# A change to a kernel

A Trainium2 kernel in Tile for eight cores. Each change is traced through the code before it is run; then its result is given, and at the end why.

## The inputs

From the reference program:

~~~python
kernel_name = 'mk_decoder_postln_d1_seqx_r4_336016'
~~~

The reference program's inputs, by name, type and shape, before any split over the cores:

~~~text
x: bfloat16 [16, 256, 512]
ctx_512: bfloat16 [16, 256, 128]
L0_attn_Wq: bfloat16 [3, 512, 512]
L0_attn_Wk: bfloat16 [3, 512, 512]
L0_attn_Wv: bfloat16 [3, 512, 512]
L0_attn_fc_w: bfloat16 [512, 512]
L0_attn_fc_b: bfloat16 [512]
L0_xattn_Wq: bfloat16 [512, 512]
L0_xattn_Wkv_expand: bfloat16 [1024, 128]
L0_xattn_Wout: bfloat16 [512, 512]
L0_ffn_gate_w: bfloat16 [64, 512]
L0_ffn_w_gate: bfloat16 [64, 512, 352]
L0_ffn_w_up: bfloat16 [64, 512, 352]
L0_ffn_w_down: bfloat16 [64, 352, 512]
L0_ffn_sh_gate: bfloat16 [704, 512]
L0_ffn_sh_up: bfloat16 [704, 512]
L0_ffn_sh_down: bfloat16 [512, 704]
~~~

## The kernel

This version passes the check below. Parts that the changes do not touch are left out, as marked.

~~~python
import numpy as np
import concourse.bass as bass
import concourse.tile as tile
from concourse import mybir
from concourse.kernels.custom_comms import mesh
BF = mybir.dt.bfloat16
F16 = mybir.dt.float16
F32 = mybir.dt.float32
U32 = mybir.dt.uint32
ALU = mybir.AluOpType
ACT = mybir.ActivationFunctionType
AX = mybir.AxisListType
RG = [list(range(8))]
CORES = ("core_a", "core_b", "hbm")
H, F, FSH, NE, CAP = 512, 352, 704, 64, 128
def input_shard_spec():
    return {
        "L0_attn_Wq": (None, None, CORES),
        "L0_ffn_w_gate": (CORES, None, None),
        "L0_ffn_w_up": (CORES, None, None),
        "L0_ffn_w_down": (CORES, None, None),
    }
def kernel(tc, ins, outs):
    with tc.sbuf_pool(name="sb", bufs=1) as sb, tc.psum_pool(name="pp", bufs=1) as pp:
        Kern(tc, ins, outs[0], sb, pp).run()
def drain(gen):
    for _ in gen:
        pass
class Kern:
    def __init__(self, tc, ins, out, sb, pp):
        self.tc, self.nc, self.ins, self.out, self.sb, self.pp = tc, tc.nc, ins, out, sb, pp
        nc = tc.nc
        self.V, self.S, self.G, self.T = nc.vector, nc.scalar, nc.gpsimd, nc.tensor
        self.ev = 0
        self.debt = 0.0
        self.ew = {}
        self.filler = iter(())
    def t(self, name, shape, dt, bufs=1, tag=None):
        kw = {} if tag is None else {"tag": tag}
        return self.sb.tile(shape, dt, name=name, bufs=bufs, **kw)
    def k2(self, name, shape, dt):
        return self.t(name, shape, dt, 9, "K2")
    def w4(self, name, shape, dt=BF):
        return self.t(name, shape, dt, 4, "W4")
    def m8(self, name, shape, dt=BF):
        return self.t(name, shape, dt, 4, "M8")
    def big(self, name, shape, dt=BF):
        return self.t(name, shape, dt, 3, "BIG")
    def bank(self):
        return self.pp.tile([128, 512], F32, name="mm", bufs=4)
    def bank2(self):
        return self.pp.tile([128, 2, 512], F32, name="s", bufs=2)
    def main(self, gen):
        for _, slack in gen:
            self.debt += slack
            while self.debt > 0:
                c = next(self.filler, None)
                if c is None:
                    self.debt = 0.0
                    break
                self.debt -= c[0]
    def copy(self, out_, in_):
        self.ev += 1
        if self.ev % 5 in (1, 3):
            self.V.tensor_copy(out=out_, in_=in_)
        else:
            self.S.copy(out=out_, in_=in_)
    def transpose_to(self, dst, blocks):
        dt = blocks[0].dtype
        tp = self.pp.tile([128, 1024], dt, name="tp", bufs=4, tag="mm")
        o = 0
        for s in blocks:
            n, m = s.shape[0], s.shape[1]
            self.T.transpose(tp[0:m, o:o + n], s, (self.ident16 if dt == F16 else self.ident)[0:n, 0:n])
            o += n
        src = tp[0:m, 0:o]
        if len(dst.shape) == 3:
            src = src.rearrange("p (a b) -> p a b", a=dst.shape[1])
        self.copy(dst, src)
    def weight_T(self, dst, nat, nrt=4, nct=4):
        for ct in range(0, nct, 2):
            blocks = [nat[:, rt, c * 128:(c + 1) * 128] for c in (ct, ct + 1) for rt in range(nrt)]
            self.transpose_to(dst[:, ct:ct + 2, :], blocks)
            yield 0.55, 0
    def layernorm(self, src, dst):
        V, G = self.V, self.G
        st = self.t("st", [128, 6], F32, 2)
        V.bn_stats(out=st[:], in_=src)
        mv = self.t("mv", [128, 2], F32, 2)
        V.bn_aggr(out=mv[:], in_=st[:])
        r = self.t("rs", [128, 1], F32, 2)
        G.tensor_scalar(out=r[:], in0=mv[:, 1:2], scalar1=1e-5, scalar2=None, op0=ALU.add)
        G.tensor_tensor(out=r[:], in0=r[:], in1=self.mhalf[:], op=ALU.pow)
        V.tensor_scalar(out=dst, in0=src, scalar1=mv[:, 0:1], scalar2=r[:], op0=ALU.subtract, op1=ALU.mult)
    def run(self):
        nc, tc = self.nc, self.tc
        self.pid = nc.partition_id()
        self.x2all = [nc.dram_tensor(f"x2_all{b}", [2048, H], F16) for b in range(2)]
        self.ytab = [nc.dram_tensor(f"y_tab{b}", [2048 + 128, H], BF) for b in range(2)]
        self.x1, self.x1T, self.x2h, self.x2T, self.wms, self.y = {}, {}, {}, {}, {}, {}
        self.first_loads()
        self.consts()
        drain(self.products())
        drain(self.prep())
        for h in range(3):
            drain(self.scores(0, h))
        self.filler = self.second_half()
        self.zero_table(0)
        ET = mybir.EngineType
        with tc.manual_schedule(engines={ET.PE, ET.Activation, ET.DVE, ET.Pool}):
            self.main(self.attn_out(0))
            self.main(self.xattn(0))
            self.main(self.route(0))
            while not self.ew:
                next(self.filler)
            self.main(self.experts(0))
            drain(self.filler)
            drain(self.final(0, True))
        with tc.If(self.more > 0):
            self.zero_table(1)
            drain(self.route(1))
            drain(self.experts(1))
            drain(self.final(1, True))
    def second_half(self):
        for h in range(3):
            yield from self.scores(1, h)
        yield from self.attn_out(1)
        yield from self.shared_prep()
        self.ew = {e: self.load_expert(e) for e in range(8)}
        yield from self.shared(0)
        yield from self.xattn(1)
        yield from self.shared(1)
        yield from self.final(1, False)
    def zero_table(self, b):
        self.nc.sync.dma_start(out=self.ytab[b][:, :].rearrange("(a p) e -> p a e", p=128), in_=self.zero[:].unsqueeze(1).broadcast_to([128, 17, 512]))
    def consts(self):
        sb, V, G = self.sb, self.V, self.G
        def mk(name, shape, dt, fill):
            x = self.t(name, shape, dt)
            G.memset(x[:], fill)
            return x
        def asel(x, pattern, op, fill, base, cm):
            G.affine_select(out=x[:], in_=x[:], pattern=pattern, compare_op=op, fill=fill, base=base, channel_multiplier=cm)
        self.ident = mk("ident", [128, 128], BF, 1.0)
        asel(self.ident, [[1, 128]], ALU.is_equal, 0.0, 0, -1)
        self.ident16 = self.t("ident16", [128, 128], F16)
        G.tensor_copy(out=self.ident16[:], in_=self.ident[:])
        self.mhalf = mk("mhalf", [128, 1], F32, -0.5)
        self.ones1 = mk("ones1", [1, 128], BF, 1.0)
        self.maskneg = mk("maskneg", [128, 128], F32, 0.0)
        asel(self.maskneg, [[-1, 128]], ALU.is_ge, -1.0e30, 0, 1)
        self.sel = mk("sel", [128, 4, 128], F16, 0.0)
        for i in range(4):
            asel(self.sel, [[1, 4], [0, 128]], ALU.not_equal, 1.0, 32 * i, -1)
        self.triu = mk("triu", [128, 128], BF, 1.0)
        asel(self.triu, [[1, 128]], ALU.is_ge, 0.0, 0, -1)
        self.bsu = mk("bsu", [128, 8, 16], BF, 1.0)
        asel(self.bsu, [[16, 8], [1, 16]], ALU.is_gt, 0.0, 0, -1)
        asel(self.bsu, [[-16, 8], [0, 16]], ALU.is_ge, 0.0, 0, 1)
        self.onesq = mk("onesq", [128, 128], BF, 1.0)
        zero = mk("zero", [128, 512], BF, 0.0)
        def iota(name, n, base, cm, step=1):
            x = self.t(name, [128, n], F32)
            G.iota(x[:], pattern=[[step, n]], base=base, channel_multiplier=cm, allow_small_or_imprecise_dtypes=True)
            return x
        self.iota_c = iota("iota_c", 128, 0, 0)
        self.iota_p = iota("iota_p", 1, 0, 1)
        self.iota_p1 = iota("iota_p1", 1, 1, 1)
        self.dump = iota("dump", 1, 2048, 1)
        memb = mk("memb", [128, 8], F32, 1.0)
        asel(memb, [[-16, 8]], ALU.is_ge, 0.0, 0, 1)
        asel(memb, [[16, 8]], ALU.is_ge, 0.0, 15, -1)
        gb = self.t("gb", [128, 8], F32)
        G.iota(gb[:], pattern=[[-2048, 8]], base=0, channel_multiplier=128, allow_small_or_imprecise_dtypes=True)
        self.gbX = self.t("gbX", [128, 8], BF)
        V.tensor_tensor(out=self.gbX[:], in0=gb[:], in1=memb[:], op=ALU.mult)
        self.par = self.t("par", [128, 2], F32)
        V.tensor_reduce(out=self.par[:], in_=memb[:].rearrange("p (a b) -> p b a", b=2), axis=AX.X, op=ALU.add)
        self.lim = self.t("lim", [128, 2], F32)
        V.tensor_scalar(out=self.lim[:], in0=self.par[:], scalar1=200.0, scalar2=None, op0=ALU.mult)
        self.zero = zero
    def first_loads(self):
        nc, ins, pid = self.nc, self.ins, self.pid
        self.xn = self.t("xn", [128, 2, 2, 512], BF)
        self.Wk = self.big("Wk", [128, 3, 4, 512])
        self.Wqs = self.t("Wqs", [128, 3, 4, 2, 64], BF, tag="hsh")
        for j in range(2):
            for h in range(3):
                (nc.sync if j == 0 else nc.scalar).dma_start(out=self.Wqs[:, h, :, j, :], in_=ins["L0_attn_Wq"][h, :, :].rearrange("(k p) e -> p k e", p=128))
        for h in range(3):
            for j, eng in ((0, nc.sync), (2, nc.scalar)):
                eng.dma_start(out=self.Wk[:, h, j:j + 2, :], in_=ins["L0_attn_Wk"][h, j * 128:(j + 2) * 128, :].rearrange("(k p) e -> p k e", p=128))
            if h == 0:
                for b in range(2):
                    nc.sync.dma_start(out=self.xn[:, b, :, :], in_=ins["x"][bass.ds(pid + 8 * b, 1), :, :].rearrange("o (q p) e -> p (o q) e", p=128))
        self.fcb = self.t("fcb", [1, 512], BF)
        nc.scalar.dma_start(out=self.fcb[:], in_=ins["L0_attn_fc_b"][:].unsqueeze(0))
    def nat(self, src, kt, cols, eng=None):
        w = self.w4("nat", [128, 4, 512])
        ap = w[:].rearrange("p a b -> p (a b)")[:, 0:kt * cols].rearrange("p (a b) -> p a b", a=kt)
        (eng or self.nc.sync).dma_start(out=ap, in_=src.rearrange("(k p) e -> p k e", p=128))
        return ap
    def products(self):
        T, V, S = self.T, self.V, self.S
        self.M = []
        for h in range(3):
            mh = self.k2("mh", [128, 512], BF)
            p = self.bank()
            for k in range(4):
                T.matmul(p[:], self.Wqs[:, h, k, :, :].rearrange("p a e -> p (a e)"), self.Wk[:, h, k, :], start=k == 0, stop=k == 3)
            S.copy(out=mh[:], in_=p[:])
            V.tensor_tensor(out=mh[64:128, :], in0=p[64:128, :], in1=mh[64:128, :], op=ALU.subtract)
            m = self.m8("M", [128, 8, 512])
            mesh.tile_mesh_allgather_device(self.tc, m[:], mh[:], "R p f -> S p R f", replica_groups=RG)
            self.M.append(m)
            yield 1.05, 0
        self.xd = self.m8("xd", [128, 8, 512])
        self.xT = self.t("xT", [128, 4, 512], BF)
        for et in range(0, 4, 2):
            self.transpose_to(self.xT[:, et:et + 2, :], [self.xn[:, b, q, e * 128:(e + 1) * 128] for e in (et, et + 1) for b in range(2) for q in range(2)])
        for r in range(8):
            lo = (r % 2) * 64
            for j in range(2):
                self.copy(self.xd[64 * j:64 * j + 64, r, :], self.xT[lo:lo + 64, r // 2, :])
        self.pT = self.t("pT", [128, 12, 256], F16)
        self.rz = self.t("rz", [128, 12], F32)
    def scores(self, b, h):
        T, V, S, xT = self.T, self.V, self.S, self.xT
        sc = 1.0 / float(np.sqrt(512.0))
        cb = slice(b * 256, (b + 1) * 256)
        yhi, ylo = self.k2("yhi", [128, 4, 256], BF), self.k2("ylo", [128, 4, 256], BF)
        for e2 in range(0, 4, 2):
            p = self.bank()
            for j in range(2):
                c = slice((e2 + j) * 128, (e2 + j + 1) * 128)
                for r in range(8):
                    T.matmul(p[:, j * 256:(j + 1) * 256], self.M[h][:, r, c], self.xd[:, r, cb], start=r == 0, stop=r == 7)
            pv = p[:].rearrange("p (a b) -> p a b", a=2)
            S.copy(out=yhi[:, e2:e2 + 2, :], in_=pv)
            V.tensor_tensor(out=ylo[:, e2:e2 + 2, :], in0=pv, in1=yhi[:, e2:e2 + 2, :], op=ALU.subtract)
            yield 2.1, 0
        p = self.bank()
        for mt in range(2):
            i = 0
            for k in range(4):
                for y in (yhi, ylo):
                    T.matmul(p[:, mt * 256:(mt + 1) * 256], xT[:, k, b * 256 + mt * 128:b * 256 + (mt + 1) * 128], y[:, k, :], start=i == 0, stop=i == 7)
                    i += 1
        idx = (b * 3 + h) * 2
        mx = self.t("mx", [128, 2], F32, 2)
        V.tensor_reduce(out=mx[:], in_=p[:].rearrange("p (m n) -> p m n", m=2), axis=AX.X, op=ALU.max)
        ng = self.t("ng", [128, 2], F32, 2)
        V.tensor_scalar(out=ng[:], in0=mx[:], scalar1=-sc, scalar2=None, op0=ALU.mult)
        z = self.t("zz", [128, 2], F32, 2)
        for mt in range(2):
            S.activation(out=self.pT[:, idx + mt, :], in_=p[:, mt * 256:(mt + 1) * 256], func=ACT.Exp, bias=ng[:, mt:mt + 1], scale=sc, accum_out=z[:, mt:mt + 1])
        z3 = self.t("z3", [128, 2], F32, 2)
        V.tensor_scalar(out=z3[:], in0=z[:], scalar1=3.0, scalar2=None, op0=ALU.mult)
        V.reciprocal(out=self.rz[:, idx:idx + 2], in_=z3[:])
        yield 2.1, 0
    def prep(self):
        nc, ins, pid, T, G = self.nc, self.ins, self.pid, self.T, self.G
        wvn = self.big("wvn", [128, 3, 4, 512])
        for h in range(3):
            nc.scalar.dma_start(out=wvn[:, h, :, :], in_=ins["L0_attn_Wv"][h, :, :].rearrange("(k p) e -> p k e", p=128))
        self.wvT = self.big("wvT", [128, 3, 4, 512])
        for h in range(3):
            yield from self.weight_T(self.wvT[:, h, :, :], wvn[:, h, :, :])
        self.fcT = self.t("fcT", [128, 4, 512], BF)
        yield from self.weight_T(self.fcT, self.nat(ins["L0_attn_fc_w"][:, :], 4, 512))
        wkvT = self.k2("wkvT", [128, 1024], BF)
        n = self.nat(ins["L0_xattn_Wkv_expand"][:, :], 8, 128)
        self.transpose_to(wkvT[:], [n[:, k, :] for k in range(8)])
        cT = self.k2("cT", [128, 512], BF)
        cn = self.k2("cn", [128, 2, 2, 128], BF)
        for b in range(2):
            nc.sync.dma_start(out=cn[:, b, :, :], in_=ins["ctx_512"][bass.ds(pid + 8 * b, 1), :, :].rearrange("o (q p) e -> p (o q) e", p=128))
        self.transpose_to(cT[:], [cn[:, b, q, :] for b in range(2) for q in range(2)])
        self.kT = self.t("kT", [128, 4, 512], F16)
        self.va = self.t("va", [128, 4, 16, 33], F16)
        G.memset(self.va[:], 1.0)
        yield 0.8, 0
        for ot in range(4):
            p = self.bank()
            T.matmul(p[:], wkvT[:, ot * 128:(ot + 1) * 128], cT[:], start=True, stop=True)
            self.copy(self.kT[:, ot, :], p[:])
            p = self.bank()
            T.matmul(p[:], cT[:, ot * 128:(ot + 1) * 128], wkvT[:, 512:1024], start=True, stop=True)
            self.copy(self.va[:, ot, :, 0:32], p[:].rearrange("p (h d) -> p h d", h=16))
            yield 0.5, 0
        self.wqxT = self.t("wqxT", [128, 4, 512], BF)
        yield from self.weight_T(self.wqxT, self.nat(ins["L0_xattn_Wq"][:, :], 4, 512))
        self.woT = self.t("woT", [128, 4, 512], BF)
        yield from self.weight_T(self.woT, self.nat(ins["L0_xattn_Wout"][:, :], 4, 512))
        self.gwT = self.t("gwT", [128, 4, 64], BF)
        gwn = self.k2("gwn", [64, 512], BF)
        nc.sync.dma_start(out=gwn[:], in_=ins["L0_ffn_gate_w"][:, :])
        self.transpose_to(self.gwT[:].rearrange("p a b -> p (a b)"), [gwn[:, ct * 128:(ct + 1) * 128] for ct in range(4)])
        yield 0.3, 0
    def shared_prep(self):
        nc, ins = self.nc, self.ins
        self.sgT = self.t("sgT", [128, 4, 704], BF)
        self.suT = self.t("suT", [128, 4, 704], BF)
        self.sdT = self.t("sdT", [128, 6, 512], BF)
        tail = self.k2("shtail", [64, 2, 512], BF)
        for j, (src, dst) in enumerate(((ins["L0_ffn_sh_gate"], self.sgT), (ins["L0_ffn_sh_up"], self.suT))):
            a = self.nat(src[0:512, :], 4, 512)
            b2 = self.nat(src[512:640, :], 1, 512)
            nc.sync.dma_start(out=tail[:, j, :], in_=src[640:704, :])
            for ct in range(4):
                c = slice(ct * 128, (ct + 1) * 128)
                self.transpose_to(dst[:, ct, :], [a[:, k, c] for k in range(4)] + [b2[:, 0, c], tail[:, j, c]])
                yield 0.45, 0
        sd = ins["L0_ffn_sh_down"]
        a = self.nat(sd[:, 0:512], 4, 512)
        b2 = self.nat(sd[:, 512:704], 4, 192)
        for ft in range(0, 4, 2):
            self.transpose_to(self.sdT[:, ft:ft + 2, :], [a[:, k, f * 128:(f + 1) * 128] for f in (ft, ft + 1) for k in range(4)])
            yield 0.55, 0
        self.transpose_to(self.sdT[:, 4, :], [b2[:, k, 0:128] for k in range(4)])
        self.transpose_to(self.sdT[0:64, 5, :], [b2[:, k, 128:192] for k in range(4)])
        yield 0.55, 0
    def load_expert(self, e):
        nc, ins = self.nc, self.ins
        full = self.m8("ew", [128, 8 * F + 3 * 512])
        w = full[:, 0:8 * F].rearrange("p (a k f) -> p a k f", a=2, k=4)
        wd = full[:, 8 * F:8 * F + 3 * 512].rearrange("p (k f) -> p k f", k=3)
        for j, n in enumerate(("w_gate", "w_up")):
            nc.sync.dma_start(out=w[:, j, :, :], in_=ins["L0_ffn_" + n][e, :, :].rearrange("(k p) f -> p k f", p=128))
        nc.sync.dma_start(out=wd[:, 0:2, :], in_=ins["L0_ffn_w_down"][e, 0:256, :].rearrange("(k p) f -> p k f", p=128))
        nc.sync.dma_start(out=wd[0:96, 2, :], in_=ins["L0_ffn_w_down"][e, 256:352, :])
        return w, wd
    def attn_out(self, b):
        T, V, S, G = self.T, self.V, self.S, self.G
        v2 = self.big("v2", [128, 2, 6, 512])
        vhi, vlo = v2[:, 0, :, :], v2[:, 1, :, :]
        for h in range(3):
            for mt in range(2):
                idx, j = (b * 3 + h) * 2 + mt, h * 2 + mt
                p = self.bank()
                for k in range(4):
                    T.matmul(p[:], self.xT[:, k, b * 256 + mt * 128:b * 256 + (mt + 1) * 128], self.wvT[:, h, k, :], start=k == 0, stop=k == 3)
                S.activation(out=vhi[:, j, :], in_=p[:], func=ACT.Copy, scale=self.rz[:, idx:idx + 1])
                V.scalar_tensor_tensor(out=vlo[:, j, :], in0=p[:], scalar=self.rz[:, idx:idx + 1], in1=vhi[:, j, :], op0=ALU.mult, op1=ALU.subtract)
                yield 1.05, 0
        ahi = self.k2("ahi", [128, 4, 256], BF)
        alo = self.k2("alo", [128, 4, 256], BF)
        for dt in range(0, 4, 2):
            p = self.bank()
            for jj in range(2):
                i = 0
                for j in range(6):
                    for v in (vhi, vlo):
                        T.matmul(p[:, jj * 256:(jj + 1) * 256], v[:, j, (dt + jj) * 128:(dt + jj + 1) * 128], self.pT[:, b * 6 + j, :], start=i == 0, stop=i == 11)
                        i += 1
            pv = p[:].rearrange("p (a b) -> p a b", a=2)
            S.copy(out=ahi[:, dt:dt + 2, :], in_=pv)
            V.tensor_tensor(out=alo[:, dt:dt + 2, :], in0=pv, in1=ahi[:, dt:dt + 2, :], op=ALU.subtract)
            yield 3.1, 0
        x1 = self.x1[b] = self.t("x1", [128, 2, 512], F32, bufs=2)
        x1b = self.k2("x1b", [128, 2, 512], F16)
        x1T = self.x1T[b] = self.k2("x1T", [128, 4, 256], F16)
        for q in range(2):
            p = self.bank()
            T.matmul(p[:], self.ident[:], self.xn[:, b, q, :], start=True, stop=False)
            T.matmul(p[:], self.ones1[:], self.fcb[:], start=False, stop=False)
            i = 0
            for k in range(4):
                for a in (ahi, alo):
                    T.matmul(p[:], a[:, k, q * 128:(q + 1) * 128], self.fcT[:, k, :], start=False, stop=i == 7)
                    i += 1
            self.layernorm(p[:], x1[:, q, :])
            G.tensor_copy(out=x1b[:, q, :], in_=x1[:, q, :])
            yield 2.6, 0.5 + 2.5 * q
        self.transpose_to(x1T[:], [x1b[:, q, et * 128:(et + 1) * 128] for et in range(4) for q in range(2)])
        yield 0.55, 1
    def xattn(self, b):
        T, V, S, G = self.T, self.V, self.S, self.G
        sc2 = 1.0 / float(np.sqrt(32.0))
        kT, va, x1T, x1 = self.kT, self.va, self.x1T[b], self.x1[b]
        kc = b * 256
        qT = self.k2("qT", [128, 4, 256], F16)
        for ot in range(0, 4, 2):
            p = self.bank()
            for o in (ot, ot + 1):
                for k in range(4):
                    T.matmul(p[:, (o - ot) * 256:(o - ot + 1) * 256], self.wqxT[:, k, o * 128:(o + 1) * 128], x1T[:, k, :], start=k == 0, stop=k == 3)
            self.copy(qT[:, ot:ot + 2, :], p[:].rearrange("p (a b) -> p a b", a=2))
            yield 1.05, 0.3
        nmx = self.t("nmx", [128, 2, 4, 32], F16, 2)
        G.memset(nmx[:], 0.0)
        for hg in range(4):
            for ip in range(2):
                s = self.bank2()
                for j in range(2):
                    r = slice(32 * (2 * ip + j), 32 * (2 * ip + j) + 32)
                    T.matmul(s[:, j, 0:128], qT[r, hg, 0:128], kT[r, hg, kc:kc + 128], start=True, stop=True)
                    T.matmul(s[:, j, 128:384], qT[r, hg, 128:256], kT[r, hg, kc:kc + 256], start=True, stop=True)
                for lo in (0, 256):
                    V.tensor_tensor(out=s[:, :, lo:lo + 128], in0=s[:, :, lo:lo + 128], in1=self.maskneg[:].unsqueeze(1).broadcast_to([128, 2, 128]), op=ALU.add)
                mx = self.t("mx2", [128, 2, 2], F32, 2)
                V.tensor_reduce(out=mx[:, 0, :], in_=s[:, :, 0:128], axis=AX.X, op=ALU.max)
                V.tensor_reduce(out=mx[:, 1, :], in_=s[:, :, 128:384], axis=AX.X, op=ALU.max)
                V.tensor_scalar(out=nmx[:, :, 2 * ip:2 * ip + 2, hg], in0=mx[:], scalar1=-1.0, scalar2=None, op0=ALU.mult)
                yield 1.6, 1.4
        nmT = self.t("nmT", [128, 2, 128], F16, 2)
        self.transpose_to(nmT[:].rearrange("p a b -> p (a b)"), [nmx[:, q, :, :].rearrange("p a b -> p (a b)") for q in range(2)])
        nmb = nmT[:].rearrange("p a q -> p (a q)")
        P = self.big("P", [128, 4, 4, 384], F16)
# ... lines 410 to 425 left out
        for hh in range(2):
            for q in range(2):
                ob = self.bank()
                o = ob[:, 0:264].rearrange("p (a d) -> p a d", a=8)
                for j in range(8):
                    hd = hh * 8 + j
                    hg, i = hd // 4, hd % 4
                    if q == 0:
                        T.matmul(o[:, j, :], P[:, hg, i, 0:128], va[:, 2 * b, hd, :], start=True, stop=True)
                    else:
                        T.matmul(o[:, j, :], P[:, hg, i, 128:256], va[:, 2 * b, hd, :], start=True, stop=False)
                        T.matmul(o[:, j, :], P[:, hg, i, 256:384], va[:, 2 * b + 1, hd, :], start=False, stop=True)
                rzx = self.t("rzx", [128, 8, 1], F32, 2)
                V.reciprocal(out=rzx[:], in_=o[:, :, 32:33])
                V.tensor_tensor(out=o_sb[:, q, hh * 256:(hh + 1) * 256].rearrange("p (a d) -> p a d", a=8), in0=o[:, :, 0:32], in1=rzx[:].broadcast_to([128, 8, 32]), op=ALU.mult)
                yield 0.8, 0.5
        oT = self.k2("oT", [128, 4, 256], F16)
        self.transpose_to(oT[:], [o_sb[:, q, et * 128:(et + 1) * 128] for et in range(4) for q in range(2)])
        yield 0.55, 1
        x2h = self.x2h[b] = self.k2("x2h", [128, 2, 512], F16)
        x2l = self.k2("x2l", [128, 2, 512], F16)
        for q in range(2):
            p = self.bank()
            for k in range(4):
                T.matmul(p[:], oT[:, k, q * 128:(q + 1) * 128], self.woT[:, k, :], start=k == 0, stop=k == 3)
            V.tensor_tensor(out=x1[:, q, :], in0=p[:], in1=x1[:, q, :], op=ALU.add)
            self.layernorm(x1[:, q, :], x1[:, q, :])
            S.copy(out=x2h[:, q, :], in_=x1[:, q, :])
            V.tensor_tensor(out=x2l[:, q, :], in0=x1[:, q, :], in1=x2h[:, q, :], op=ALU.subtract)
            yield 1.5, 1 + 2 * q
        x2T = self.x2T[b] = self.t("x2T", [128, 4, 256], F16, bufs=2)
        x2lT = self.k2("x2lT", [128, 4, 256], F16)
        self.transpose_to(x2T[:], [x2h[:, q, et * 128:(et + 1) * 128] for et in range(4) for q in range(2)])
        self.transpose_to(x2lT[:], [x2l[:, q, et * 128:(et + 1) * 128] for et in range(4) for q in range(2)])
        yield 1.1, 0.8
        wms = self.wms[b] = self.t("wms", [128, 2, 64], BF, 2)
        for n in range(2):
            p = self.bank()
            i = 0
            for k in range(4):
                for xx in (x2T, x2lT):
                    T.matmul(p[:, 0:64], xx[:, k, n * 128:(n + 1) * 128], self.gwT[:, k, :], start=i == 0, stop=i == 7)
                    i += 1
            lg = self.t("lg", [128, 64], F32, 2)
            V.tensor_copy(out=lg[:], in_=p[:, 0:64])
            m8 = self.t("m8", [128, 8], F32, 2)
            V.max(out=m8[:], in_=lg[:])
            nm = self.t("nm", [128, 1], F32, 2)
# ... lines 474 to 485 left out
    def route(self, b):
        T, V, S, G, tc = self.T, self.V, self.S, self.G, self.tc
# ... lines 488 to 492 left out
        V.tensor_copy(out=wo[:].rearrange("p e g -> p g e"), in_=wma[:].rearrange("p r (q e) -> p (r q) e", q=2)[:, :, bass.ds(self.nc.vector.partition_id() * 8, 8)])
        wflat = wo[:].rearrange("p e g -> p (e g)")
        msk = self.t("msk", [128, 128], BF)
        V.tensor_scalar(out=msk[:], in0=wflat, scalar1=0.0, scalar2=None, op0=ALU.is_ge)
        wr = self.t("wr", [128, 128], BF)
        V.tensor_scalar(out=wr[:], in0=wflat, scalar1=0.0, scalar2=None, op0=ALU.max)
# ... lines 499 to 503 left out
        V.tensor_copy(out=tot[:], in_=p[:, 127:128])
        T.matmul(p[:, 384:385], self.bsu[:].rearrange("p a b -> p (a b)"), tot[:], start=True, stop=True)
        cnt = self.t("cnt", [128, 8], F32, 2)
        V.tensor_reduce(out=cnt[:], in_=p[:, 256:384].rearrange("p (e g) -> p e g", e=8), axis=AX.X, op=ALU.add)
        oex = self.t("oex", [128, 1], F32)
        V.tensor_copy(out=oex[:], in_=p[:, 384:385])
        oin = self.t("oin", [128, 1], F32)
        V.tensor_tensor(out=oin[:], in0=oex[:], in1=tot[:], op=ALU.add)
# ... lines 512 to 517 left out
        A = self.t("A", [128, 128], F32)
        V.tensor_scalar(out=A[:], in0=self.iota_c[:], scalar1=oex[:], scalar2=None, op0=ALU.is_ge)
        oh = self.t("oh", [128, 128], BF)
        V.scalar_tensor_tensor(out=oh[:], in0=self.iota_c[:], scalar=oin[:], in1=A[:], op0=ALU.is_lt, op1=ALU.mult)
# ... lines 522 to 524 left out
        V.tensor_copy(out=base[:], in_=pb[:, 0:8])
# ... lines 526 to 543 left out
        V.tensor_tensor(out=idf[:], in0=tl[:], in1=base[:], op=ALU.add)
        vld = self.t("vld", [128, 8], F32)
        V.tensor_scalar(out=vld[:], in0=cnt[:], scalar1=self.iota_p[:], scalar2=None, op0=ALU.is_gt)
# ... lines 547 to 553 left out
        V.tensor_scalar(out=dm[:], in0=idf[:], scalar1=self.dump[:], scalar2=None, op0=ALU.subtract)
        V.tensor_tensor(out=dm[:], in0=dm[:], in1=vld[:], op=ALU.mult)
        V.tensor_scalar(out=dm[:], in0=dm[:], scalar1=self.dump[:], scalar2=None, op0=ALU.add)
        ids_s = self.t("ids_s", [128, 8], U32, 2)
        ids_g = self.t("ids_g", [128, 8], U32, 2)
        V.tensor_copy(out=ids_s[:], in_=dm[:])
        V.tensor_scalar(out=idf[:], in0=idf[:], scalar1=2047.0, scalar2=None, op0=ALU.min)
        V.tensor_copy(out=ids_g[:], in_=idf[:])
# ... lines 562 to 565 left out
    def remaining(self, wma):
        T, V, nc = self.T, self.V, self.nc
        am = self.k2("am", [128, 1024], BF)
        V.tensor_scalar(out=am[:], in0=wma[:].rearrange("p r f -> p (r f)"), scalar1=0.0, scalar2=None, op0=ALU.is_ge)
        c2 = self.t("c2", [128, 2, 64], F32)
        for j in range(2):
            p = self.bank()
            T.matmul(p[:], self.onesq[:], am[:, j * 512:(j + 1) * 512], start=True, stop=True)
            V.tensor_reduce(out=c2[:, j, :], in_=p[:].rearrange("p (t e) -> p e t", e=64), axis=AX.X, op=ALU.add)
        call = self.t("call", [128, 64], F32)
        V.tensor_tensor(out=call[:], in0=c2[:, 0, :], in1=c2[:, 1, :], op=ALU.add)
        mn = self.t("mn", [128, 1], F32)
        V.tensor_reduce(out=mn[:], in_=call[:], axis=AX.X, op=ALU.min)
        fl = self.t("fl", [128, 1], U32)
        V.tensor_scalar(out=fl[:], in0=mn[:], scalar1=float(CAP), scalar2=None, op0=ALU.is_lt)
        self.more = nc.values_load(fl[0:1, 0:1], min_val=0, max_val=1)
    def shared(self, b):
        T, V, S = self.T, self.V, self.S
        x2T, x2f = self.x2T[b], self.x1[b]
        hsh = self.t("hsh", [128, 6, 256], BF)
        for ft in range(6):
            m = 128 if ft < 5 else 64
            p = self.bank()
            for j, w in enumerate((self.sgT, self.suT)):
                for k in range(4):
                    T.matmul(p[0:m, j * 256:(j + 1) * 256], w[:, k, ft * 128:ft * 128 + m], x2T[:, k, :], start=k == 0, stop=k == 3)
            self.silu_mul(hsh[0:m, ft, :], p[0:m, 0:256], p[0:m, 256:512], [m, 256])
            yield 1.05, 0
        for q in range(2):
            p = self.bank()
            for ft in range(6):
                m = 128 if ft < 5 else 64
                T.matmul(p[:], hsh[0:m, ft, q * 128:(q + 1) * 128], self.sdT[0:m, ft, :], start=ft == 0, stop=ft == 5)
            V.tensor_tensor(out=x2f[:, q, :], in0=p[:], in1=x2f[:, q, :], op=ALU.add)
            yield 1.6, 0
    def silu_mul(self, out_, g, u, shape):
        V, S = self.V, self.S
        n = int(np.prod(shape[1:]))
        th = self.t("th", [128, 384], F16, 2)[0:shape[0], 0:n]
        t2 = self.t("t2", [128, 384], F32, 2)[0:shape[0], 0:n]
        if len(shape) == 3:
            th = th.rearrange("p (a b) -> p a b", a=shape[1])
            t2 = t2.rearrange("p (a b) -> p a b", a=shape[1])
        S.activation(out=th, in_=g, func=ACT.Tanh, scale=0.5)
        V.scalar_tensor_tensor(out=t2, in0=th, scalar=1.0, in1=g, op0=ALU.add, op1=ALU.mult)
        V.scalar_tensor_tensor(out=out_, in0=t2, scalar=0.5, in1=u, op0=ALU.mult, op1=ALU.mult)
    def experts(self, b):
        T, V, S, G, tc = self.T, self.V, self.S, self.G, self.tc
        ids_g, ids_s, wsel = self.lists
        xgs = {}
        def gather(e):
            xgs[e] = self.t("xg", [128, 512], F16, 4)
            G.indirect_dma_start(out=xgs[e][:], out_offset=None, in_=self.x2all[b][:, :], in_offset=bass.IndirectOffsetOnAxis(ap=ids_g[:, e:e + 1], axis=0))
        for e in range(4):
            gather(e)
# ... lines 621 to 656 left out
        T, V, tc = self.T, self.V, self.tc
# ... lines 658 to 672 left out
~~~

## The check

Each version is built for the chip and then run in the instruction-level simulator with its race detector on. The run must end, and the outputs must be finite and agree with the reference within bounds. A version can fail by a data race, a semaphore race, a deadlock, NaN or inf, wrong values, a read of memory that it has not written, or a refusal by the build. The simulator fills memory that was never written with NaN and refuses most reads of bytes that still belong to an earlier tile. Tile gives a tile its slot at its first write; tiles of one tag take their slots in the order in which the code first writes them, while other ready work may be reordered; a deadlock over slots is found when the kernel is built.

## Change 1, to the kernel above

~~~diff
--- before.py
+++ after.py
@@ -16,6 +16,14 @@
 def input_shard_spec():
     return {
         "L0_attn_Wq": (None, None, CORES),
+        "L0_attn_Wv": (None, CORES, None),
+        "L0_attn_fc_w": (CORES, None),
+        "L0_xattn_Wq": (CORES, None),
+        "L0_xattn_Wkv_expand": (CORES, None),
+        "L0_xattn_Wout": (CORES, None),
+        "L0_ffn_sh_gate": (CORES, None),
+        "L0_ffn_sh_up": (CORES, None),
+        "L0_ffn_sh_down": (CORES, None),
         "L0_ffn_w_gate": (CORES, None, None),
         "L0_ffn_w_up": (CORES, None, None),
         "L0_ffn_w_down": (CORES, None, None),
@@ -40,10 +48,8 @@
         return self.sb.tile(shape, dt, name=name, bufs=bufs, **kw)
     def k2(self, name, shape, dt):
         return self.t(name, shape, dt, 9, "K2")
-    def w4(self, name, shape, dt=BF):
-        return self.t(name, shape, dt, 4, "W4")
     def m8(self, name, shape, dt=BF):
-        return self.t(name, shape, dt, 4, "M8")
+        return self.t(name, shape, dt, 5, "M8")
     def big(self, name, shape, dt=BF):
         return self.t(name, shape, dt, 3, "BIG")
     def bank(self):
@@ -70,18 +76,13 @@
         tp = self.pp.tile([128, 1024], dt, name="tp", bufs=4, tag="mm")
         o = 0
         for s in blocks:
-            n, m = s.shape[0], s.shape[1]
+            n, m = s.shape[0], int(np.prod(s.shape[1:]))
             self.T.transpose(tp[0:m, o:o + n], s, (self.ident16 if dt == F16 else self.ident)[0:n, 0:n])
             o += n
         src = tp[0:m, 0:o]
         if len(dst.shape) == 3:
             src = src.rearrange("p (a b) -> p a b", a=dst.shape[1])
         self.copy(dst, src)
-    def weight_T(self, dst, nat, nrt=4, nct=4):
-        for ct in range(0, nct, 2):
-            blocks = [nat[:, rt, c * 128:(c + 1) * 128] for c in (ct, ct + 1) for rt in range(nrt)]
-            self.transpose_to(dst[:, ct:ct + 2, :], blocks)
-            yield 0.55, 0
     def layernorm(self, src, dst):
         V, G = self.V, self.G
         st = self.t("st", [128, 6], F32, 2)
@@ -99,11 +100,16 @@
         self.ytab = [nc.dram_tensor(f"y_tab{b}", [2048 + 128, H], BF) for b in range(2)]
         self.x1, self.x1T, self.x2h, self.x2T, self.wms, self.y = {}, {}, {}, {}, {}, {}
         self.first_loads()
-        self.consts()
+        cs = self.consts()
+        next(cs)
+        self.transposed_x()
         drain(self.products())
-        drain(self.prep())
+        self.weights()
+        drain(cs)
+        self.context()
         for h in range(3):
             drain(self.scores(0, h))
+        drain(self.keys())
         self.filler = self.second_half()
         self.zero_table(0)
         ET = mybir.EngineType
@@ -125,7 +131,10 @@
         for h in range(3):
             yield from self.scores(1, h)
         yield from self.attn_out(1)
-        yield from self.shared_prep()
+        self.sgu = self.t("sgu", [128, 8, 8, 88], BF)
+        for j in range(8):
+            (self.G if j % 2 else self.V).tensor_copy(out=self.sgu[:, j, :, :], in_=self.w3[:, :, j * 88:(j + 1) * 88])
+            yield 0.3, 0
         self.ew = {e: self.load_expert(e) for e in range(8)}
         yield from self.shared(0)
         yield from self.xattn(1)
@@ -143,6 +152,7 @@
             G.affine_select(out=x[:], in_=x[:], pattern=pattern, compare_op=op, fill=fill, base=base, channel_multiplier=cm)
         self.ident = mk("ident", [128, 128], BF, 1.0)
         asel(self.ident, [[1, 128]], ALU.is_equal, 0.0, 0, -1)
+        yield 0, 0
         self.ident16 = self.t("ident16", [128, 128], F16)
         G.tensor_copy(out=self.ident16[:], in_=self.ident[:])
         self.mhalf = mk("mhalf", [128, 1], F32, -0.5)
@@ -193,13 +203,56 @@
             if h == 0:
                 for b in range(2):
                     nc.sync.dma_start(out=self.xn[:, b, :, :], in_=ins["x"][bass.ds(pid + 8 * b, 1), :, :].rearrange("o (q p) e -> p (o q) e", p=128))
+        wn = self.big("wn", [128, 3 * 512 + 5 * 512 + 704 + 128])
+        o = 0
+        self.wn = {}
+        for n, rows, cols, src in (
+            ("v0", 64, 512, ins["L0_attn_Wv"][0, :, :]), ("v1", 64, 512, ins["L0_attn_Wv"][1, :, :]), ("v2", 64, 512, ins["L0_attn_Wv"][2, :, :]),
+            ("fc", 64, 512, ins["L0_attn_fc_w"][:, :]), ("xq", 64, 512, ins["L0_xattn_Wq"][:, :]), ("xo", 64, 512, ins["L0_xattn_Wout"][:, :]),
+            ("kv", 128, 128, ins["L0_xattn_Wkv_expand"][:, :]), ("sg", 88, 512, ins["L0_ffn_sh_gate"][:, :]), ("su", 88, 512, ins["L0_ffn_sh_up"][:, :]),
+            ("sd", 64, 704, ins["L0_ffn_sh_down"][:, :]),
+        ):
+            self.wn[n] = wn[0:rows, o:o + cols]
+            nc.scalar.dma_start(out=self.wn[n], in_=src)
+            o += cols
+        self.cn = self.k2("cn", [128, 2, 2, 128], BF)
+        for b in range(2):
+            nc.sync.dma_start(out=self.cn[:, b, :, :], in_=ins["ctx_512"][bass.ds(pid + 8 * b, 1), :, :].rearrange("o (q p) e -> p (o q) e", p=128))
+        self.gwn = self.k2("gwn", [64, 512], BF)
+        nc.sync.dma_start(out=self.gwn[:], in_=ins["L0_ffn_gate_w"][:, :])
         self.fcb = self.t("fcb", [1, 512], BF)
         nc.scalar.dma_start(out=self.fcb[:], in_=ins["L0_attn_fc_b"][:].unsqueeze(0))
-    def nat(self, src, kt, cols, eng=None):
-        w = self.w4("nat", [128, 4, 512])
-        ap = w[:].rearrange("p a b -> p (a b)")[:, 0:kt * cols].rearrange("p (a b) -> p a b", a=kt)
-        (eng or self.nc.sync).dma_start(out=ap, in_=src.rearrange("(k p) e -> p k e", p=128))
-        return ap
+    def transposed_x(self):
+        self.xd = self.m8("xd", [128, 8, 512])
+        self.xT = self.t("xT", [128, 4, 512], BF)
+        for et in range(0, 4, 2):
+            self.transpose_to(self.xT[:, et:et + 2, :], [self.xn[:, b, q, e * 128:(e + 1) * 128] for e in (et, et + 1) for b in range(2) for q in range(2)])
+        xx = self.m8("xx", [128, 4, 8, 2, 64])
+        for t in range(4):
+            src = self.xn[:, t // 2, t % 2, :].rearrange("p (r e) -> p r e", r=8).unsqueeze(2).broadcast_to([128, 8, 2, 64])
+            (self.V if t % 2 else self.G).tensor_copy(out=xx[:, t, :, :, :], in_=src)
+        for r in range(0, 8, 2):
+            self.transpose_to(self.xd[:, r:r + 2, :], [xx[:, t, r0, :, :].rearrange("p a e -> p (a e)") for r0 in (r, r + 1) for t in range(4)])
+    def weights(self):
+        tc, G, wn = self.tc, self.G, self.wn
+        stg = self.big("stg", [128, 768 + 896 + 1088])
+        g1, g2, g3 = stg[:, 0:768], stg[:, 768:1664], stg[:, 1664:2752]
+        blk = lambda n: [wn[n][:, k * 128:(k + 1) * 128] for k in range(4)]
+        gather = lambda dst, src: mesh.tile_mesh_allgather_device(tc, dst[:], src, "R p f -> S p R f", replica_groups=RG)
+        self.transpose_to(g1, blk("v0") + blk("v1") + blk("v2"))
+        self.wv = self.big("wv", [128, 8, 768])
+        gather(self.wv, g1)
+        self.transpose_to(g2, blk("fc") + blk("xq") + blk("xo") + [wn["kv"]])
+        self.w2 = self.t("w2all", [128, 8, 896], BF)
+        gather(self.w2, g2)
+        G.memset(g3[:, 704 + 320:1088], 0.0)
+        self.transpose_to(g3[:, 0:704], blk("sg") + blk("su"))
+        self.transpose_to(g3[:, 704:704 + 320], [wn["sd"][:, 128 * t:128 * t + 128] for t in range(5)])
+        self.transpose_to(g3[0:64, 704 + 320:1088], [wn["sd"][:, 640:704]])
+        self.w3 = self.big("w3", [128, 8, 704])
+        gather(self.w3, g3[:, 0:704])
+        self.sd = self.t("sd", [128, 8, 384], BF)
+        gather(self.sd, g3[:, 704:1088])
     def products(self):
         T, V, S = self.T, self.V, self.S
         self.M = []
@@ -214,14 +267,6 @@
             mesh.tile_mesh_allgather_device(self.tc, m[:], mh[:], "R p f -> S p R f", replica_groups=RG)
             self.M.append(m)
             yield 1.05, 0
-        self.xd = self.m8("xd", [128, 8, 512])
-        self.xT = self.t("xT", [128, 4, 512], BF)
-        for et in range(0, 4, 2):
-            self.transpose_to(self.xT[:, et:et + 2, :], [self.xn[:, b, q, e * 128:(e + 1) * 128] for e in (et, et + 1) for b in range(2) for q in range(2)])
-        for r in range(8):
-            lo = (r % 2) * 64
-            for j in range(2):
-                self.copy(self.xd[64 * j:64 * j + 64, r, :], self.xT[lo:lo + 64, r // 2, :])
         self.pT = self.t("pT", [128, 12, 256], F16)
         self.rz = self.t("rz", [128, 12], F32)
     def scores(self, b, h):
@@ -258,68 +303,28 @@
         V.tensor_scalar(out=z3[:], in0=z[:], scalar1=3.0, scalar2=None, op0=ALU.mult)
         V.reciprocal(out=self.rz[:, idx:idx + 2], in_=z3[:])
         yield 2.1, 0
-    def prep(self):
-        nc, ins, pid, T, G = self.nc, self.ins, self.pid, self.T, self.G
-        wvn = self.big("wvn", [128, 3, 4, 512])
-        for h in range(3):
-            nc.scalar.dma_start(out=wvn[:, h, :, :], in_=ins["L0_attn_Wv"][h, :, :].rearrange("(k p) e -> p k e", p=128))
-        self.wvT = self.big("wvT", [128, 3, 4, 512])
-        for h in range(3):
-            yield from self.weight_T(self.wvT[:, h, :, :], wvn[:, h, :, :])
-        self.fcT = self.t("fcT", [128, 4, 512], BF)
-        yield from self.weight_T(self.fcT, self.nat(ins["L0_attn_fc_w"][:, :], 4, 512))
-        wkvT = self.k2("wkvT", [128, 1024], BF)
-        n = self.nat(ins["L0_xattn_Wkv_expand"][:, :], 8, 128)
-        self.transpose_to(wkvT[:], [n[:, k, :] for k in range(8)])
+    def context(self):
+        T, G = self.T, self.G
         cT = self.k2("cT", [128, 512], BF)
-        cn = self.k2("cn", [128, 2, 2, 128], BF)
-        for b in range(2):
-            nc.sync.dma_start(out=cn[:, b, :, :], in_=ins["ctx_512"][bass.ds(pid + 8 * b, 1), :, :].rearrange("o (q p) e -> p (o q) e", p=128))
-        self.transpose_to(cT[:], [cn[:, b, q, :] for b in range(2) for q in range(2)])
+        self.transpose_to(cT[:], [self.cn[:, b, q, :] for b in range(2) for q in range(2)])
+        self.gwT = self.t("gwT", [128, 4, 64], BF)
+        self.transpose_to(self.gwT[:].rearrange("p a b -> p (a b)"), [self.gwn[:, ct * 128:(ct + 1) * 128] for ct in range(4)])
         self.kT = self.t("kT", [128, 4, 512], F16)
         self.va = self.t("va", [128, 4, 16, 33], F16)
         G.memset(self.va[:], 1.0)
-        yield 0.8, 0
+        self.cT = cT
+    def keys(self):
+        T, w2, cT = self.T, self.w2, self.cT
+        self.wqT = self.t("wqT", [128, 4, 8, 64], BF)
+        self.V.tensor_copy(out=self.wqT[:], in_=w2[:, :, 256:512].rearrange("p r (k e) -> p k r e", k=4))
         for ot in range(4):
             p = self.bank()
-            T.matmul(p[:], wkvT[:, ot * 128:(ot + 1) * 128], cT[:], start=True, stop=True)
+            T.matmul(p[:], w2[:, ot, 768:896], cT[:], start=True, stop=True)
             self.copy(self.kT[:, ot, :], p[:])
             p = self.bank()
-            T.matmul(p[:], cT[:, ot * 128:(ot + 1) * 128], wkvT[:, 512:1024], start=True, stop=True)
+            T.matmul(p[:], cT[:, ot * 128:(ot + 1) * 128], w2[:, 4:8, 768:896], start=True, stop=True)
             self.copy(self.va[:, ot, :, 0:32], p[:].rearrange("p (h d) -> p h d", h=16))
             yield 0.5, 0
-        self.wqxT = self.t("wqxT", [128, 4, 512], BF)
-        yield from self.weight_T(self.wqxT, self.nat(ins["L0_xattn_Wq"][:, :], 4, 512))
-        self.woT = self.t("woT", [128, 4, 512], BF)
-        yield from self.weight_T(self.woT, self.nat(ins["L0_xattn_Wout"][:, :], 4, 512))
-        self.gwT = self.t("gwT", [128, 4, 64], BF)
-        gwn = self.k2("gwn", [64, 512], BF)
-        nc.sync.dma_start(out=gwn[:], in_=ins["L0_ffn_gate_w"][:, :])
-        self.transpose_to(self.gwT[:].rearrange("p a b -> p (a b)"), [gwn[:, ct * 128:(ct + 1) * 128] for ct in range(4)])
-        yield 0.3, 0
-    def shared_prep(self):
-        nc, ins = self.nc, self.ins
-        self.sgT = self.t("sgT", [128, 4, 704], BF)
-        self.suT = self.t("suT", [128, 4, 704], BF)
-        self.sdT = self.t("sdT", [128, 6, 512], BF)
-        tail = self.k2("shtail", [64, 2, 512], BF)
-        for j, (src, dst) in enumerate(((ins["L0_ffn_sh_gate"], self.sgT), (ins["L0_ffn_sh_up"], self.suT))):
-            a = self.nat(src[0:512, :], 4, 512)
-            b2 = self.nat(src[512:640, :], 1, 512)
-            nc.sync.dma_start(out=tail[:, j, :], in_=src[640:704, :])
-            for ct in range(4):
-                c = slice(ct * 128, (ct + 1) * 128)
-                self.transpose_to(dst[:, ct, :], [a[:, k, c] for k in range(4)] + [b2[:, 0, c], tail[:, j, c]])
-                yield 0.45, 0
-        sd = ins["L0_ffn_sh_down"]
-        a = self.nat(sd[:, 0:512], 4, 512)
-        b2 = self.nat(sd[:, 512:704], 4, 192)
-        for ft in range(0, 4, 2):
-            self.transpose_to(self.sdT[:, ft:ft + 2, :], [a[:, k, f * 128:(f + 1) * 128] for f in (ft, ft + 1) for k in range(4)])
-            yield 0.55, 0
-        self.transpose_to(self.sdT[:, 4, :], [b2[:, k, 0:128] for k in range(4)])
-        self.transpose_to(self.sdT[0:64, 5, :], [b2[:, k, 128:192] for k in range(4)])
-        yield 0.55, 0
     def load_expert(self, e):
         nc, ins = self.nc, self.ins
         full = self.m8("ew", [128, 8 * F + 3 * 512])
@@ -339,7 +344,7 @@
                 idx, j = (b * 3 + h) * 2 + mt, h * 2 + mt
                 p = self.bank()
                 for k in range(4):
-                    T.matmul(p[:], self.xT[:, k, b * 256 + mt * 128:b * 256 + (mt + 1) * 128], self.wvT[:, h, k, :], start=k == 0, stop=k == 3)
+                    T.matmul(p[:], self.xT[:, k, b * 256 + mt * 128:b * 256 + (mt + 1) * 128], self.wv[:, :, (h * 4 + k) * 64:(h * 4 + k + 1) * 64], start=k == 0, stop=k == 3)
                 S.activation(out=vhi[:, j, :], in_=p[:], func=ACT.Copy, scale=self.rz[:, idx:idx + 1])
                 V.scalar_tensor_tensor(out=vlo[:, j, :], in0=p[:], scalar=self.rz[:, idx:idx + 1], in1=vhi[:, j, :], op0=ALU.mult, op1=ALU.subtract)
                 yield 1.05, 0
@@ -367,7 +372,7 @@
             i = 0
             for k in range(4):
                 for a in (ahi, alo):
-                    T.matmul(p[:], a[:, k, q * 128:(q + 1) * 128], self.fcT[:, k, :], start=False, stop=i == 7)
+                    T.matmul(p[:], a[:, k, q * 128:(q + 1) * 128], self.w2[:, :, k * 64:(k + 1) * 64], start=False, stop=i == 7)
                     i += 1
             self.layernorm(p[:], x1[:, q, :])
             G.tensor_copy(out=x1b[:, q, :], in_=x1[:, q, :])
@@ -384,7 +389,7 @@
             p = self.bank()
             for o in (ot, ot + 1):
                 for k in range(4):
-                    T.matmul(p[:, (o - ot) * 256:(o - ot + 1) * 256], self.wqxT[:, k, o * 128:(o + 1) * 128], x1T[:, k, :], start=k == 0, stop=k == 3)
+                    T.matmul(p[:, (o - ot) * 256:(o - ot + 1) * 256], self.wqT[:, k, 2 * o:2 * o + 2, :].rearrange("p r e -> p (r e)"), x1T[:, k, :], start=k == 0, stop=k == 3)
             self.copy(qT[:, ot:ot + 2, :], p[:].rearrange("p (a b) -> p a b", a=2))
             yield 1.05, 0.3
         nmx = self.t("nmx", [128, 2, 4, 32], F16, 2)
@@ -447,7 +452,7 @@
         for q in range(2):
             p = self.bank()
             for k in range(4):
-                T.matmul(p[:], oT[:, k, q * 128:(q + 1) * 128], self.woT[:, k, :], start=k == 0, stop=k == 3)
+                T.matmul(p[:], oT[:, k, q * 128:(q + 1) * 128], self.w2[:, :, 512 + k * 64:512 + (k + 1) * 64], start=k == 0, stop=k == 3)
             V.tensor_tensor(out=x1[:, q, :], in0=p[:], in1=x1[:, q, :], op=ALU.add)
             self.layernorm(x1[:, q, :], x1[:, q, :])
             S.copy(out=x2h[:, q, :], in_=x1[:, q, :])
@@ -586,16 +591,17 @@
         for ft in range(6):
             m = 128 if ft < 5 else 64
             p = self.bank()
-            for j, w in enumerate((self.sgT, self.suT)):
+            for j in range(2):
                 for k in range(4):
-                    T.matmul(p[0:m, j * 256:(j + 1) * 256], w[:, k, ft * 128:ft * 128 + m], x2T[:, k, :], start=k == 0, stop=k == 3)
+                    w = self.sgu[:, j * 4 + k, :, :].rearrange("p r f -> p (r f)")
+                    T.matmul(p[0:m, j * 256:(j + 1) * 256], w[:, ft * 128:ft * 128 + m], x2T[:, k, :], start=k == 0, stop=k == 3)
             self.silu_mul(hsh[0:m, ft, :], p[0:m, 0:256], p[0:m, 256:512], [m, 256])
             yield 1.05, 0
         for q in range(2):
             p = self.bank()
             for ft in range(6):
                 m = 128 if ft < 5 else 64
-                T.matmul(p[:], hsh[0:m, ft, q * 128:(q + 1) * 128], self.sdT[0:m, ft, :], start=ft == 0, stop=ft == 5)
+                T.matmul(p[:], hsh[0:m, ft, q * 128:(q + 1) * 128], self.sd[0:m, :, ft * 64:(ft + 1) * 64], start=ft == 0, stop=ft == 5)
             V.tensor_tensor(out=x2f[:, q, :], in0=p[:], in1=x2f[:, q, :], op=ALU.add)
             yield 1.6, 0
     def silu_mul(self, out_, g, u, shape):
~~~

### Trace

**1. Hunks, in order.**
- Shard spec: eight more weights split over cores (Wv on dim 1, the others on rows).
- `w4` removed; tag M8 goes from 4 to 5 slots; tag BIG stays at `self.t(name, shape, dt, 3, "BIG")`.
- `transpose_to`: `m` becomes a product; `weight_T` removed.
- `run`: `consts` becomes a generator, paused after `ident`; order is now transposed_x, products, weights, rest of consts, context, scores(0,·), keys.
- `second_half`: `shared_prep` replaced by eight copies of `w3` into `sgu`.
- `first_loads`: `wn` (BIG), `cn` and `gwn` (K2).
- `transposed_x`: `xd`, `xx` (M8), `xT`.
- `weights`: `stg`, `wv`, `w3` (BIG), `w2all`, `sd`, four all-gathers.
- `prep` split into `context` and `keys`.
- Operands in attn_out, xattn and shared now read the gathered tiles.

**2. Columns of `wn` and `stg`.** Widths: 3·512 + 3·512 + 128 + 2·512 + 704 = 4928. Declared: 1536 + 2560 + 704 + 128 = 4928. g1 is 12 blocks of 64 rows = 768; g2 is 12·64 + 128 = 896; g3 is 8·88 = 704, then 5·64 = 320, then 64, ending at 1088. 768 + 896 + 1088 = 2752, the width of `stg`. Each transposition fits the 1024 two-byte columns of one 2 KiB bank.

**3. Unwritten bytes in g3?** The last block `wn["sd"][:, 640:704]` has m = 64, so only partitions 0-63 are written. `G.memset(g3[:, 704 + 320:1088], 0.0)` covers all 128 beforehand, and the all-gather reads only written bytes.

**4. Index meaning.** `wv[p, r, (h*4+k)*64+j]` is Wv[h, 64r+j, 128k+p]; the matmul reads k with all r, giving 512 columns in order. For `w2`: fc at 0, xq at 256, xo at 512, kv at 768, which match the four reads. kv has 128 rows per rank, so `w2[:, ot, 768:896]` is key block ot, and ranks 4-7 are the values. `w3` column (4j+k)·88 matches `j * 88` over eight copies, and `sgu` flattened over r and f gives 704 columns. `sd[p, r, 64t+j]` is down[64r+j, 128t+p]; ft = 5 reads 64 partitions. No index fault.

**5. `xd`.** `xx[:, t, r, 0:2, :]` repeats channels 64r..64r+63 twice. Transposed, partition 64j+i of `xd[:, r, token]` holds channel 64r+i, the same as the removed copies. Two r times four t of 128 columns = 1024. Four-way shape and bf16 identity agree.

**6. Constants before their write?** `transposed_x`, `products` and `weights` use only `ident` among the constants, written before `yield 0, 0`. `drain(cs)` comes before `scores` and before anything using `ident16`. Order closes this.

**7. Space.** Removed per partition: W4 16384, fcT, wqxT and woT 12288, sgT and suT 11264, sdT 6144; total 46080. Added: one M8 slot 8704, w2all 14336, wqT 4096, sd 6144, sgu 11264; total 44544. BIG's maximum stays 12288 (Wk, `wv`, P). The total shrinks.

**8. M8 and K2 slots.** M8: xd, xx, M0, M1, M2 fill five. `ew` 0 takes the slot of `xx`, dead after its transposes; the next ones follow scores(1,·), which come earlier in the filler. K2: cn, gwn, three mh, cT leave three of nine; scores(0,0) takes yhi and ylo, and later ones reuse cn, gwn and mh, whose readers are past. cT is last read in `keys`, before the manual region. Nothing blocks.

**9. BIG slots up to the manual region.** Wk slot 0, wn slot 1, stg slot 2. `wv` needs a slot: Wk's readers are in `products`, drained earlier, so slot 0. `w3` is first written after the last transposition of `wn`, so slot 1. `v2` of b = 0 takes slot 2 once the last gather has read `stg`. Then who frees `wv` and `w3`? `wv` is read by `attn_out(1)`. `w3` is read by the `sgu` copies, which `second_half` issues after `yield from self.attn_out(1)`. So from attn_out(0) up to the first write of v2(1), slots 0 and 1 are held, leaving one slot for v2(0), P(0) and v2(1). Before the change only `wvT` lasted so long, leaving two.

**10. Which is first written next, P(0) or v2(1)?** `main` adds slack and pulls filler while the debt is positive. attn_out(0) slack: 0.5 + 3.0 + 1 = 4.5. xattn(0) before P: 2·0.3 + 8·1.4 = 11.8. Sum 16.3. Filler starts with scores(1,0..2): nine items of 2.1 = 18.9. After eight items, 16.8 has been paid, so by `P = self.big("P", ...)` eight are out and v2(1) is not begun. P(0) takes slot 2, freed by v2(0)'s last matmul.

**11. Does v2(1) begin while P(0) is live?** The ninth item needs total slack above 16.8; the tenth, the first of attn_out(1), needs above 18.9, 2.6 more than at P. Lines 410 to 425, where P is filled, are left out, so their slack is not known. After them the P-reading loop yields 0.5 four times, three of them before its last matmuls: 1.5. The left-out part therefore has to bring more than 1.1. The neighbouring score passes give 1.4 per half group, and this part handles all sixteen heads again with exponentials, so a total above 1.1 is probable though not shown.

**12. Consequence in that case.** The first item of attn_out(1) writes `vhi[:, 0, :]` with `S.activation`. It needs a BIG slot. Slot 2 is P(0), released only by later matmuls of xattn(0); slot 0 is `wv`, read by later matmuls of attn_out(1) itself; slot 1 is `w3`, read by copies after attn_out(1). `manual_schedule` names PE, Activation, DVE and Pool, so the written order is taken to hold there. The Activation write waits on P(0)'s release; PE's remaining reads of P(0) stand later, and any exponentials of P(0) and bank evacuations queued after the blocked write stand behind it. Nothing can advance: a cycle over slots, found at build.

**13. Otherwise.** If the left-out slack were 1.1 or less, v2(1) would start after P(0)'s last read and take slot 2 in order; P(1) would later find `wv` and `w3` dead.

**14. Remaining operands.** `sgu` copies on Pool touch SBUF only. Rhs `wv[:, :, 64 columns]` is three-dimensional with 512 elements, within one bank. `wqT` is copied before its first read in xattn. The Trainium skill's PSUM rules are not newly strained.

**15. Weighing.** Data layout, space and write-before-read close. The one fault followed to an end is BIG with three slots, two held by `wv` and `w3`, while v2(1) is interleaved into P(0)'s life. It rests on slack in left-out lines, probably large enough. The forecast is a deadlock over slots; a pass is the alternative.

Verdict before the run: it deadlocks (chance of passing: 30 in 100).

### Result

The version deadlocked.

~~~text
concourse.bass_interp.DeadlockException: Deadlock detected!
Tile ew_1673 (needed by I-1674, InstDMACopy from kernel.py::334) is waiting for a slot of tag 'M8' of pool 'sb' (bufs=5); all of that tag's slots are held by ew_1648, ew_1653, ew_1658, ew_1663, ew_1668.
Tile v2_1144 (needed by I-1150, InstActivation from kernel.py::348) is waiting for a slot of tag 'BIG' of pool 'sb' (bufs=3); all of that tag's slots are held by P_1084, w3_325, wv_275.
Tile s_1181 (needed by I-1182, InstMatmult from kernel.py::422) is waiting for a slot of tag 's' (without tag= or offset=, a tile's tag is its name) of pool 'pp' (bufs=2); all of that tag's slots are held by s_1152, s_1171.
If the tiles on a line above must be live at the same time, raise bufs= for their tag or give some of them another tag.
Core 0, ins I-1151, InstTensorScalarPtr from kernel.py::349 deadlocked waiting for instruction I-1150, InstActivation from kernel.py::348 to complete in instruction I-1151
Core 0, ins I-1161, InstActivation from kernel.py::426 deadlocked waiting for instruction I-1150, InstActivation from kernel.py::348 to start in instruction I-1161
Core 0, ins I-1167, InstActivation from kernel.py::348 deadlocked waiting for instruction I-1161, InstActivation from kernel.py::426 to start in instruction I-1167
Core 0, ins I-1168, InstTensorScalarPtr from kernel.py::349 deadlocked waiting for instruction I-1167, InstActivation from kernel.py::348 to complete in instruction I-1168
Core 0, ins I-1168, InstTensorScalarPtr from kernel.py::349 deadlocked waiting for instruction I-1151, InstTensorScalarPtr from kernel.py::349 to start in instruction I-1168
Core 0, ins I-1169, InstTensorScalarAffineSelect from kernel.py::429 deadlocked waiting for instruction I-1161, InstActivation from kernel.py::426 to complete in instruction I-1169
[cut]
~~~

## Trying a fix

Steps 9 to 12 found it. `v2_1144` (tag `BIG`, bufs=3) is attn_out(1)'s tile, first written by I-1150 at line 348; its slots are held by `P_1084`, `w3_325` and `wv_275`. The repair must retire `w3` before attn_out(1), so the `sgu` copies go first, without extra memory.

~~~diff
--- before.py
+++ after.py
@@ -131,9 +131,9 @@
         for h in range(3):
             yield from self.scores(1, h)
-        yield from self.attn_out(1)
         self.sgu = self.t("sgu", [128, 8, 8, 88], BF)
         for j in range(8):
             (self.G if j % 2 else self.V).tensor_copy(out=self.sgu[:, j, :, :], in_=self.w3[:, :, j * 88:(j + 1) * 88])
             yield 0.3, 0
+        yield from self.attn_out(1)
         self.ew = {e: self.load_expert(e) for e in range(8)}
         yield from self.shared(0)
~~~

`sgu` has its own tag, so its copies need only `w3` and wait for nothing in attn_out(1). `v2` of b = 1 then takes the slot of `w3` beside `P` and `wv`; `P` of b = 1 comes after the last read of `wv`. Space is unchanged. The risks are the shifted interleaving over the nine K2 slots and a numeric or race fault that the deadlock hid. The waiting `ew_1673` should clear as experts are used. Chance of passing: 77 in 100.

The patched version passed the check.

The run confirms that the deadlock is gone and nothing hidden shows; it was not run on a chip. The patch cures the fault for the check. It gives up `attn_out(1)`'s earlier place: eight copies, 2.4 of filler, now precede it. "must retire `w3`" is too strong: the message also offers a larger bufs= or another tag. No other printed place needs mending.

## Why change 1 failed

The pool's rule, which the message does not print, is that a tile keeps its slot until its last access, however early its data could have been used. The written order binds here because `manual_schedule` names DVE and Pool too, so the `w3` copies could not go ahead. Before the change `shared_prep` used W4 and K2 tiles, so the shared weights held no BIG slot.

On a chip. The build stops while the instructions are being ordered, so no program exists and nothing reaches a chip.

The trace in hindsight. Steps 9 and 12 decided it: two slots held when `attn_out(1)` begins, and its first Activation write behind a live `P`.

Step 11's slack beyond the printed lines was a guess from left-out lines; the result settles that v2(1) started while P(0) was live, so step 13's alternative did not happen.

In the patched version the first item of `attn_out(1)` needs total slack above 18.9 + 2.4 = 21.3, so it may start later against P(0). The cure does not rest on that delay: the last reads of `w3` are now written before v2(1), whenever it starts.

The sums recounted hold: 4928, 2752, 16.3 of slack against 18.9, and 46080 removed against 44544 added.

To carry over. When a change gives long-lived tiles slots of a rotating tag, count the slots left while two interleaved generators run; where a manual schedule fixes the engines' order, take each tile's last reader in written order, not its data need.
